# A change to a kernel

A Trainium2 kernel in raw Bass. Each change is traced through the code before it is run; then its result is given, and at the end why.

## The inputs

From the reference program:

~~~python
kernel_name = 'mk_gnn_resnorm_d1_gnn_r8_849a8b'
_drawn_inputs = setup_inputs
def setup_inputs(seed: int=0):
    np.random.seed(seed)
    _w = jnp.asarray
    def _rec_inputs():
        import jax
        import jax.numpy as jnp
        _gk = jax.random.key(seed)
        x = -0.0005121 + 1.001 * jax.random.normal(jax.random.fold_in(_gk, 1), (12500, 32), jnp.float32)
        src = jax.random.randint(jax.random.fold_in(_gk, 2), (400000,), 0, 12500, jnp.int32)
        dst = jax.random.randint(jax.random.fold_in(_gk, 3), (400000,), 0, 12500, jnp.int32)
        _o = jnp.argsort(dst, stable=True)
        src = src[_o]
        dst = dst[_o]
        edge_attr_32 = -9.77346e-05 + 0.999888 * jax.random.normal(jax.random.fold_in(_gk, 12), (400000, 32), jnp.float32)
        return (x, src, dst, edge_attr_32)
    x, src, dst, edge_attr_32 = _rec_inputs()
    def _L0_gnn_setup():
        import jax, jax.numpy as jnp
        import numpy as np
        N_NODES = 12500
        N_EDGES = 200000
        D = 32
        key = jax.random.key(seed)
        k1, k2, k3, k4, k5 = jax.random.split(key, 5)
        node_inputs = jax.random.normal(k1, (N_NODES, D), dtype=jnp.float32)
        edge_inputs = jax.random.normal(k2, (N_EDGES, D), dtype=jnp.float32)
        src = jax.random.randint(k3, (N_EDGES,), 0, N_NODES, dtype=jnp.int32)
        dst = jax.random.randint(k4, (N_EDGES,), 0, N_NODES, dtype=jnp.int32)
        lim = 1.0 / np.sqrt(D)
        W = jax.random.uniform(k5, (D, D), minval=-lim, maxval=lim, dtype=jnp.float32)
        b = jnp.zeros((D,), dtype=jnp.float32)
        eps = jnp.zeros((1,), dtype=jnp.float32)
        return {'node_inputs': node_inputs, 'edge_inputs': edge_inputs, 'src': src, 'dst': dst, 'W': W, 'b': b, 'eps': eps}
    _L0_gnn_all = _L0_gnn_setup()
    _L0_gnn_in = {k: v for k, v in _L0_gnn_all.items() if k in ('W', 'b', 'eps')}
    del _L0_gnn_all
    return {'x': x, 'src': src, 'dst': dst, 'edge_attr_32': edge_attr_32, 'L0_gnn_W': _L0_gnn_in['W'], 'L0_gnn_b': _L0_gnn_in['b'], 'L0_gnn_eps': _L0_gnn_in['eps']}
def setup_inputs(seed=0):
    import zlib
    import numpy as np
    out = dict(_drawn_inputs(seed))
    spreads = {'L0_gnn_b': (0.0, 0.708)}
    factors = {}
    for name, (base, spread) in spreads.items():
        noise = np.random.default_rng([zlib.crc32(name.encode()), seed]).standard_normal(out[name].shape)
        drawn = base * np.exp(spread * noise) if base else spread * noise
        out[name] = jnp.asarray(drawn.astype(out[name].dtype))
    for name, factor in factors.items():
        out[name] = (out[name] * factor).astype(out[name].dtype)
    return out
~~~

## The kernel

This version passes the check below. Parts that the changes do not touch are left out, as marked.

~~~python
import concourse.bass as bass
from concourse import mybir
from collections import namedtuple
from contextlib import ExitStack
Step = namedtuple("Step", "b slot use first last looks looks_on turns")
P = 128
PARTS = 3
FEATURES = 3
def gnn_kernel(nc, x, src, dst, edge, weight, bias, eps, out):
    F32, I32, BF16 = mybir.dt.float32, mybir.dt.int32, mybir.dt.bfloat16
    ALU, ACT, AX = mybir.AluOpType, mybir.ActivationFunctionType, mybir.AxisListType
    NODES, D = x.shape
    EDGES = src.shape[0]
    TILES = 23
    SHORT = EDGES // P % TILES
    BATCH, FIRST = P * TILES, P * SHORT
    BATCHES = (EDGES - FIRST) // BATCH + 1
    HALF = BATCHES // 2
    RING = 4
    PEEL = RING + 1
    LAST = (BATCHES - PEEL) % RING + RING
    ROUNDS = (BATCHES - PEEL - LAST) // RING
    ROW = TILES * D
    LOOK = 4
    POOLED = TILES - LOOK
    COLS = P * LOOK
    SIDE = P // D
    BLOCK = P * SIDE
    BLOCKS = -(-NODES // BLOCK)
    FULL = NODES // BLOCK
    REST = (NODES - FULL * BLOCK) // SIDE
    BY_ACT = 12
    BY_DVE = BLOCKS - BY_ACT
    AHEAD = 3
    WINDOW = 128
    WINDOWS = -(-NODES // WINDOW)
    PAD = (WINDOWS + 1) * WINDOW
    SUMS = PARTS * D
    MARK = 5
    MARKS = -(-TILES // MARK)
    SUM_EVERY, SIDE_AT, BACK_AT, SRC_AT = BLOCKS // MARKS, 6, 10, 18
    HIGH_AT, MID_AT, COPY_AT = 2, 7, 5
    MARK_AT, REST_AT, WINDOW_AT, LOW_AT = (3, 4, 6, 8, 9), 5, 7, 11
    NP = 125
    NT = NODES // NP
    TGROUP = 4
    OGROUP = 4
    ROUNDS_OUT = [(t, min(OGROUP, (NT - t) // SIDE)) for t in range(0, NT, OGROUP * SIDE)]
    LN_EPS = 1e-5
    ZRING = 4
    assert EDGES == FIRST + BATCH * (BATCHES - 1) and POOLED <= SHORT and BATCHES == 2 * HALF and HALF <= P
    assert NODES == NP * NT and NT % TGROUP == 0 and NT % SIDE == 0 and SUMS + D == P
    assert BLOCKS % MARKS == 0 and NODES % SIDE == 0
    by_act = [(i + 1) * BY_ACT // BLOCKS > i * BY_ACT // BLOCKS for i in range(BLOCKS)]
# ... lines 55 to 68 left out
    base_dram = nc.dram_tensor("base_dram", [1, BATCHES], F32, kind="Internal").ap()
    feat_dram = nc.dram_tensor("feat_dram", [BATCHES, FEATURES, COLS], BF16, kind="Internal").ap()
    ctx = ExitStack()
    with ctx:
        def sb(name, shape, dt=F32):
            return ctx.enter_context(nc.sbuf_tensor(name, shape, dt))
        def ps(name):
            return ctx.enter_context(nc.psum_tensor(name, [P, 512], F32))
        def sem(name):
            return ctx.enter_context(nc.semaphore(name))
# ... lines 79 to 84 left out
        win = [ps(f"win{s}") for s in range(2)]
        parts = sb("parts", [P, BLOCKS, PARTS, P], BF16)
        keys = sb("keys", [P, BLOCKS])
        minus_keys = sb("minus_keys", [P, BLOCKS])
        feat = [sb(f"feat{s}", [P, COLS], BF16) for s in range(2)]
        spread = sb("spread", [P, 2, P], BF16)
        look = sb("look", [P, BLOCKS, COLS], BF16)
        side_of = sb("side_of", [P, 1])
        side_sb = sb("side_sb", [P, COLS])
        picked_sb = sb("picked_sb", [P, COLS])
        fold = sb("fold", [P, D])
        key_sb = sb("key_sb", [P, COLS])
        src_ps = [ps(f"src_ps{s}") for s in range(2)]
        act_ps = ps("act_ps")
        found_ps = ps("found_ps")
        back_ps = ps("back_ps")
        aggX = sb("aggX", [P, PAD])
        x_sb = sb("x_sb", [NP, NT, D])
        rel = sb("rel", [P, BATCHES, TILES])
        dst_sb = rel[:, :, :].bitcast(I32)
        base_all = sb("base_all", [P, BATCHES])
        base_row = sb("base_row", [1, BATCHES], I32)
        span_row = sb("span_row", [1, BATCHES])
        span_max = sb("span_max", [1, 1], I32)
        wb = sb("wb", [P, D])
        bias_row = sb("bias_row", [1, SIDE, D])
        bias_col = sb("bias_col", [P, 1])
        one_one = sb("one_one", [1, 1])
        x_stage = sb("x_stage", [P, BLOCKS, P])
        zeros = sb("zeros", [P, 1])
        dst_b = aggX[0:HALF, 0:2 * BATCH].rearrange("p (s e) -> p s e", s=2).bitcast(I32)
# ... lines 116 to 119 left out
        dmin = sb("dmin", [HALF, 2])
        dmax = sb("dmax", [HALF, 2])
        base_i = sb("base_i", [HALF, 2], I32)
        span = sb("span", [HALF, 2])
# ... lines 124 to 138 left out
        lneps = sb("lneps", [NP, 1])
        iota = ps("iota")
        xT = win
        zT = src_ps + win
        z = [found_ps, back_ps, act_ps, iota]
        y_sb = x_sb
        var = sb("var", [NP, NT])
        rstd = sb("rstd", [NP, NT])
# ... lines 147 to 163 left out
        src_ready = sem("src_ready")
# ... lines 165 to 169 left out
        look_dve_ready = sem("look_dve_ready")
        look_used = sem("look_used")
        side_copied = sem("side_copied")
        picked = sem("picked")
        back_ready = sem("back_ready")
        dst_loaded = sem("dst_loaded")
        src_loaded = sem("src_loaded")
        x_loaded = sem("x_loaded")
        zeros_ready = sem("zeros_ready")
        aggX_cleared = sem("aggX_cleared")
        stage_cleared = sem("stage_cleared")
        bias_ready = sem("bias_ready")
        stage_loaded = sem("stage_loaded")
# ... lines 183 to 185 left out
        parts_ready = sem("parts_ready")
        feat_ready = sem("feat_ready")
        feat_written = sem("feat_written")
        bases_ready = sem("bases_ready")
        base_written = sem("base_written")
        base_rows_loaded = sem("base_rows_loaded")
        base_all_loaded = sem("base_all_loaded")
# ... lines 193 to 195 left out
        w_ready = sem("w_ready")
# ... lines 197 to 199 left out
        span_ready = sem("span_ready")
# ... lines 201 to 222 left out
        def batches(eng, step):
            def at(b, rounds):
                step(Step(b=rounds * RING + b, slot=b % RING, use=rounds + b // RING, first=b < RING, last=b == BATCHES - 1,
                          looks=b < BATCHES - 1, looks_on=b < BATCHES - 2, turns=rounds * (RING // 2) + b // 2))
            for b in range(PEEL):
                at(b, 0)
            with eng.Fori(0, ROUNDS) as i:
                for u in range(RING):
                    at(PEEL + u, i)
            for b in range(BATCHES - LAST, BATCHES):
                at(b, 0)
        def reaches(s, n):
            return not s.first or s.slot >= n
        def tiles_of(b):
            return SHORT if isinstance(b, int) and b == 0 else TILES
        def row_of(b):
            return (b - 1) % BATCHES if isinstance(b, int) else b - 1
        def messages(s, n):
            return msg[s][:, 0:n * D].rearrange("p (j f) -> p j f", f=D)
        def parts_of(s, n, part):
            return msg_parts[s % 2][:, 0:n, part, :]
        def wait_count(eng, semaphore, count):
            if not (isinstance(count, int) and count <= 0):
                eng.wait_ge(semaphore, count)
        aggX_v = aggX[:, 0:NODES].rearrange("f (p t) -> f t p", t=NT)
        def xT_group(g):
            return xT[g % 2][0:D, 0:TGROUP * NP].rearrange("f (t p) -> f t p", p=NP)
        def z_round(v, per):
            return v.rearrange("p (i r f) -> p i r f", i=per, f=D)
        def z_of(k):
            return z[k % ZRING][0:NP, 0:ROUNDS_OUT[k][1] * P]
        def sq_of(k):
            return sq[k % ZRING][0:NP, 0:ROUNDS_OUT[k][1] * P]
        def one(ap3, b):
            return ap3[bass.ds(b, 1), :, :].rearrange("o p f -> (o p) f")
        def feat_of(k):
            return feat_dram[bass.ds(k, 1), :, :].rearrange("o r c -> (o r) c")
        def load_rows(eng, to, values, in_rows, done):
            k = HALF // 16 * 16
            for s in range(2):
                eng.dma_start(to[0:k, s, :], in_rows[s * HALF:s * HALF + k, :]).then_inc(done, 16)
            eng.dma_start(to[k:HALF, 0, :], in_rows[k:HALF, :]).then_inc(done, 16)
            eng.dma_start(to[k:HALF - 1, 1, :], in_rows[HALF + k:BATCHES - 1, :]).then_inc(done, 16)
            eng.dma_start(to[HALF - 1:HALF, 1, :], values[0:BATCH].rearrange("(o e) -> o e", o=1)).then_inc(done, 16)
        @block.sync
        def _(sp):
            sp.dma_start(index[0][:, 0:SHORT], src_first).then_inc(index_loaded[0], 16)
            for b in range(1, RING):
                sp.dma_start(index[b][:, :], src_v[b - 1]).then_inc(index_loaded[b], 16)
            load_rows(sp, src_b, src, src_rows, src_loaded)
            sp.wait_ge(stage_cleared, 1)
            sp.dma_start(x_stage[:, 0:FULL, :], x_blocks).then_inc(stage_loaded, 16)
            sp.dma_start(x_stage[0:REST, FULL, :], x_rest).then_inc(stage_loaded, 16)
            sp.wait_ge(feat_ready, 1)
            sp.dma_start(feat_dram.rearrange("(s p) r c -> p s r c", s=2), feat_all[:, :, :, :]).then_inc(feat_written, 16)
            sp.wait_ge(feat_written, 16)
            sp.dma_start(feat[0][0:FEATURES, :], feat_of(0)).then_inc(feat_loaded[0], 16)
            sp.wait_ge(bases_ready, 1)
            for s in range(2):
                sp.dma_start(base_dram[:, s * HALF:(s + 1) * HALF].rearrange("o b -> b o"), dmin[:, s:s + 1]).then_inc(base_written, 16)
                sp.dma_start(base_row[0:1, s * HALF:(s + 1) * HALF], base_i[:, s:s + 1]).then_inc(base_rows_loaded, 16)
                sp.dma_start(span_row[0:1, s * HALF:(s + 1) * HALF], span[:, s:s + 1]).then_inc(base_rows_loaded, 16)
            sp.wait_ge(base_written, 32)
            sp.dma_start(base_all[:, :], base_dram.to_broadcast([P, BATCHES])).then_inc(base_all_loaded, 16)
            def load(s):
                if not s.first:
                    sp.wait_ge(rows_gathered[s.slot], s.use * (16 * POOLED))
                    sp.dma_start(index[s.slot][:, :], one(src_v, s.b - 1)).then_inc(index_loaded[s.slot], 16)
                    sp.wait_ge(msgs_ready, s.b - RING + 1)
                if s.first and s.slot == 0:
                    sp.dma_start(msg[0][:, 0:SHORT * D], edge_first).then_inc(edges_loaded[0], 16)
                else:
                    sp.dma_start(msg[s.slot][:, :], one(edge_v, s.b - 1)).then_inc(edges_loaded[s.slot], 16)
                if s.looks and not (s.first and s.slot == 0):
                    wait_count(sp, side_ready, s.b - 1)
                    sp.dma_start(feat[s.slot % 2][0:FEATURES, :], feat_of(s.b)).then_inc(feat_loaded[s.slot % 2], 16)
            batches(sp, load)
            sp.wait_ge(span_ready, 1)
            reach = sp.value_load(span_max[0:1, 0:1], min_val=0, max_val=NODES)
            with sp.If(reach >= WINDOW):
                sp.wait_ge(far_added, 1)
                sp.dma_start(index[0][:, 0:SHORT], src_first).then_inc(far_loaded, 16)
                sp.dma_start(msg[0][:, 0:SHORT * D], edge_first).then_inc(far_loaded, 16)
                with sp.Fori(0, BATCHES - 1) as row:
                    sp.wait_ge(far_added, row * WINDOWS + (WINDOWS + 1))
# ... lines 308 to 315 left out
        def _(pool):
            nc.gpsimd.iota(iota_sb[:, :], pattern=[[1, WINDOW]], base=0, channel_multiplier=0).then_inc(iota_ready, 1)
            nc.gpsimd.iota(keys_i[:, :], pattern=[[P, BLOCKS]], base=0, channel_multiplier=1).then_inc(iota_ready, 1)
            nc.gpsimd.iota(lane_i[:, :], pattern=[[0, 1]], base=0, channel_multiplier=1).then_inc(iota_ready, 1)
            def gather_tiles(slot, tiles, done):
                for j in tiles:
                    pool.indirect_dma_start(
                        rows[slot][:, j * D:(j + 1) * D], None, x,
                        bass.IndirectOffsetOnAxis(index[slot][:, j:j + 1], 0)).then_inc(done, 16)
            def gather(s):
                if not s.first:
                    pool.wait_ge(sums_ready, s.b - RING + 1)
                pool.wait_ge(index_loaded[s.slot], s.use * 16 + 16)
                pool.sem_inc(gathers_started, 1)
                if s.first and s.slot == 0:
                    gather_tiles(s.slot, range(POOLED, SHORT), first_gathered)
                gather_tiles(s.slot, range(POOLED), rows_gathered[s.slot])
# ... lines 333 to 343 left out
        def _(dve):
            steps = [0]
            def own(ins):
                steps[0] += 1
                ins.then_inc(setup_step, 1)
                dve.wait_ge(setup_step, steps[0])
            nc.vector.memset(zeros[:, :], 0.0).then_inc(zeros_ready, 1)
            nc.vector.memset(x_stage[:, FULL, :], 0.0).then_inc(stage_cleared, 1)
            nc.vector.memset(feat[0][:, :].bitcast(F32), 0.0)
            nc.vector.memset(feat[1][:, :].bitcast(F32), 0.0)
# ... lines 354 to 357 left out
            def split(v):
                return v.rearrange("b s (p j) -> b s p j", j=LOOK)
# ... lines 360 to 372 left out
            nc.vector.tensor_copy(iota[:, 0:WINDOW], iota_sb[:, :])
            nc.vector.tensor_scalar(ident[:, :], iota_sb[:, 0:P], lane[:, 0:1], None, ALU.is_equal).then_inc(ident_ready, 1)
            dve.wait_ge(ident_ready, 1)
            own(nc.vector.tensor_tensor(fold[:, :], ident[:, 0:D], ident[:, D:2 * D], ALU.add))
            for r in range(2, SIDE):
                own(nc.vector.tensor_tensor(fold[:, :], fold[:, :], ident[:, r * D:(r + 1) * D], ALU.add))
            own(nc.vector.scalar_tensor_tensor(key_rows[:, :], ident[:, 0:1], float(P), ident[:, 1:2], ALU.mult, ALU.add))
            nc.vector.tensor_copy(spread[:, 0, :], key_rows[:, :].to_broadcast([P, P]))
            nc.vector.tensor_copy(spread[:, 1, :], ident[:, 2:3].to_broadcast([P, P])).then_inc(spread_ready, 1)
            dve.wait_ge(dst_loaded, 16 * 5)
            nc.vector.tensor_reduce(dmin[:, :], dst_b, AX.X, ALU.min)
            own(nc.vector.tensor_reduce(dmax[:, :], dst_b, AX.X, ALU.max))
            nc.vector.tensor_copy(base_i[:, :], dmin[:, :])
            nc.vector.tensor_tensor(span[:, :], dmax[:, :], dmin[:, :], ALU.subtract).then_inc(bases_ready, 1)
            dve.wait_ge(stage_loaded, 32)
            for n in range(PARTS):
                done = nc.vector.tensor_copy(parts[:, :, n, :], x_stage[:, :, :])
                if n < PARTS - 1:
                    own(done)
                    own(nc.vector.tensor_tensor(x_stage[:, :, :], x_stage[:, :, :], parts[:, :, n, :], ALU.subtract))
                else:
                    done.then_inc(parts_ready, 1)
            dve.wait_ge(base_all_loaded, 48)
            bases = base_all[:, :].rearrange("p (b o) -> p b o", o=1)
            for some, n in (slice(0, BATCHES - 1), TILES), (slice(BATCHES - 1, BATCHES), SHORT):
                own(nc.vector.tensor_tensor(rel[:, some, 0:n], dst_sb[:, some, 0:n],
                                            bases[:, some, :].to_broadcast([P, some.stop - some.start, n]), ALU.subtract))
            dve.wait_ge(base_rows_loaded, 64)
            nc.vector.tensor_reduce(span_max[0:1, 0:1], span_row[0:1, :], AX.X, ALU.max).then_inc(span_ready, 1)
            dve.wait_ge(small_loaded, 32)
            nc.vector.tensor_scalar(scale[:, :], scale[:, :], 1.0, None, ALU.add)
            nc.vector.tensor_scalar(ident_c[SUMS:P, :], ident[SUMS:P, SUMS:P], 1.0 / D, None, ALU.subtract)
            own(nc.vector.tensor_reduce(bias_mean[:, :], bias_row[:, 0, :], AX.X, ALU.add))
            own(nc.vector.tensor_scalar(bias_mean[:, :], bias_mean[:, :], 1.0 / D, None, ALU.mult))
            nc.vector.tensor_scalar(bias_row[:, :, :], bias_row[:, :, :], bias_mean[:, 0:1], None, ALU.subtract).then_inc(bias_ready, 1)
            dve.wait_ge(w_ready, 2)
            nc.vector.tensor_copy(bias_col[:, :], back_ps[:, D:D + 1])
            own(nc.vector.tensor_reduce(w_mean[:, :], back_ps[:, 0:D], AX.X, ALU.add))
            own(nc.vector.tensor_scalar(w_mean[:, :], w_mean[:, :], 1.0 / D, None, ALU.mult))
            own(nc.vector.tensor_scalar(wb[:, :], back_ps[:, 0:D], w_mean[:, 0:1], None, ALU.subtract))
            nc.vector.scalar_tensor_tensor(wb[SUMS:P, :], wb[SUMS:P, :], scale[SUMS:P, 0:1], ident_c[SUMS:P, :],
                                           ALU.mult, ALU.add).then_inc(wb_ready, 1)
            def mark(slot2, which, tiles):
                shape = [P, tiles.stop - tiles.start, WINDOW]
                return nc.vector.tensor_tensor(
                    onehot[slot2][:, tiles, :], iota[:, 0:WINDOW].rearrange("p (o w) -> p o w", o=1).to_broadcast(shape),
                    which.to_broadcast(shape), ALU.is_equal)
            def mark_batch(b, slot, part):
                slot2, n = slot % 2, tiles_of(b)
                if part == 0:
                    wait_count(dve, win_ready, b - 1)
                tiles = slice(part * MARK, min((part + 1) * MARK, n))
                if tiles.start >= n:
                    return
                which = rel[:, bass.ds(row_of(b), 1), tiles].rearrange("p o j -> p (o j)").rearrange("p (j o) -> p j o", o=1)
                done = mark(slot2, which, tiles)
                if tiles.stop == n:
                    done.then_inc(onehot_ready, 1)
            def add_window(b, slot):
                base = dve.value_load(base_row[0:1, bass.ds(row_of(b), 1)], min_val=0, max_val=NODES - 1)
                dve.wait_ge(win_ready, b + 1)
                if isinstance(b, int) and b == 0:
                    dve.wait_ge(aggX_cleared, 1)
                wait_count(dve, win_added, b)
                at = aggX[0:SUMS, bass.ds(base, WINDOW)]
                nc.vector.tensor_tensor(at, at, win[slot % 2][0:SUMS, 0:WINDOW], ALU.add).then_inc(win_added, 1)
            def add_rows(s):
                dve.wait_ge(rows_gathered[s.slot], s.use * (16 * POOLED) + 16 * POOLED)
                dve.wait_ge(edges_loaded[s.slot], s.use * 16 + 16)
                to, of = msg[s.slot], rows[s.slot]
                if s.first and s.slot == 0:
                    dve.wait_ge(first_gathered, 16 * (SHORT - POOLED))
                    all_of = slice(0, SHORT * D)
                    nc.vector.tensor_tensor(to[:, all_of], of[:, all_of], to[:, all_of], ALU.add).then_inc(sums_ready, 1)
                else:
                    got, looked_up = slice(0, POOLED * D), slice(POOLED * D, ROW)
                    nc.vector.tensor_tensor(to[:, got], of[:, got], to[:, got], ALU.add).then_inc(sums_step, 1)
                    dve.wait_ge(back_ready, s.b)
                    dve.wait_ge(sums_step, s.b)
                    nc.vector.tensor_tensor(to[:, looked_up], back_ps[:, 0:LOOK * D], to[:, looked_up], ALU.add).then_inc(sums_ready, 1)
            def rest(slot, n, done):
                nc.vector.scalar_tensor_tensor(messages(slot, n), messages(slot, n), 0.0, parts_of(slot, n, 0),
                                               ALU.max, ALU.subtract).then_inc(done, 1)
            def rest_of(b, slot):
                dve.wait_ge(high_ready, b + 1)
                rest(slot, tiles_of(b), rest_ready)
            def low(slot, n, done):
                nc.vector.tensor_tensor(parts_of(slot, n, 2), messages(slot, n), parts_of(slot, n, 1), ALU.subtract).then_inc(done, 1)
            def low_of(b, slot):
                dve.wait_ge(mid_ready, b + 1)
                low(slot, tiles_of(b), msgs_ready)
            def look_up(k, slot2, i):
                bl = dve_blocks[i]
                dve.wait_ge(src_ready, k + 1)
                wait_count(dve, look_used, (k - 1) * BLOCKS + bl + 1)
                nc.vector.tensor_scalar(look[:, bl, :], src_ps[slot2][:, :], keys[:, bl:bl + 1], None,
                                        ALU.is_equal).then_inc(look_dve_ready, 1)
            def pick(s):
                dve.wait_ge(side_copied, s.b + 1)
                dve.wait_ge(look_used, s.b * BLOCKS + BLOCKS)
                wait_count(dve, back_ready, s.b)
                nc.vector.scalar_tensor_tensor(picked_sb[:, :], side_sb[:, :], side_of[:, 0:1], found_ps[:, :],
                                               ALU.is_equal, ALU.mult).then_inc(picked, 1)
            def batch(s):
                if s.first and s.slot == 0:
                    for i in range(AHEAD):
                        look_up(0, 0, i)
                if s.looks:
                    for i in range(AHEAD, BY_DVE):
                        look_up(s.b, s.slot % 2, i)
                        if reaches(s, 1):
                            if i in MARK_AT:
                                mark_batch(s.b - 1, s.slot - 1, MARK_AT.index(i))
                            if i == REST_AT:
                                rest_of(s.b - 1, (s.slot - 1) % RING)
                            if i == LOW_AT:
                                low_of(s.b - 1, (s.slot - 1) % RING)
                        if i == WINDOW_AT and reaches(s, 3):
                            add_window(s.b - 3, s.slot - 3)
                    if s.looks_on:
                        for i in range(AHEAD):
                            look_up(s.b + 1, (s.slot + 1) % 2, i)
                    pick(s)
                    add_rows(s)
                else:
                    for part in range(MARKS):
                        mark_batch(s.b - 1, s.slot - 1, part)
                    rest_of(s.b - 1, (s.slot - 1) % RING)
                    add_window(s.b - 3, s.slot - 3)
                    low_of(s.b - 1, (s.slot - 1) % RING)
                    for part in range(MARKS):
                        mark_batch(s.b, s.slot, part)
                    add_window(s.b - 2, s.slot - 2)
                    add_window(s.b - 1, s.slot - 1)
                    add_rows(s)
                    rest_of(s.b, s.slot)
                    low_of(s.b, s.slot)
                    add_window(s.b, s.slot)
            batches(dve, batch)
            dve.wait_ge(span_ready, 1)
            reach = dve.value_load(span_max[0:1, 0:1], min_val=0, max_val=NODES)
            dve.wait_ge(win_added, BATCHES)
            with dve.If(reach >= WINDOW):
                nc.vector.memset(far[:, :], 0.0).then_inc(far_added, 1)
                def add_far(b, n):
                    relb = rel[:, bass.ds(row_of(b), 1), 0:n].rearrange("p o j -> p (o j)")
                    far_n = far[:, 0:n]
                    dve.wait_ge(far_gathered, row_of(b) * (16 * TILES) + 16 * (SHORT + TILES) if n == TILES else 16 * SHORT)
                    dve.wait_ge(far_loaded, b * 32 + 32)
                    nc.vector.tensor_tensor(msg[0][:, 0:n * D], rows[0][:, 0:n * D], msg[0][:, 0:n * D], ALU.add).then_inc(far_sums, 1)
# ... lines 523 to 544 left out
            for k in range(len(ROUNDS_OUT) + 1):
                if k < len(ROUNDS_OUT):
                    t0, per = ROUNDS_OUT[k]
                    dve.wait_ge(sq_ready, k + 1)
                    nc.vector.tensor_reduce(var[:, t0:t0 + per * SIDE].rearrange("p (i r) -> p i r", i=per),
                                            z_round(sq_of(k), per), AX.X, ALU.add).then_inc(var_ready, 1)
                if k >= 1:
                    t0, per = ROUNDS_OUT[k - 1]
                    t = slice(t0, t0 + per * SIDE)
                    dve.wait_ge(std_ready, k)
                    nc.vector.reciprocal(rstd[:, t], rstd[:, t]).then_inc(rstd_ready, 1)
                    dve.wait_ge(rstd_ready, k)
                    nc.vector.tensor_tensor(
# ... lines 558 to 561 left out
        def _(act):
            act.dma_start(x_sb[:, :, :], x_v).then_inc(x_loaded, 16)
            load_rows(act, dst_b, dst, dst_rows, dst_loaded)
            for r in range(P // D):
                act.dma_start(w_rep[:, r * D:(r + 1) * D], weight).then_inc(weights_loaded, 16)
            act.dma_start(scale[:, :], eps.rearrange("(a b) -> a b", a=1).to_broadcast([P, 1])).then_inc(small_loaded, 16)
            act.dma_start(bias_row[:, :, :], bias.rearrange("(a o f) -> a o f", a=1, o=1).to_broadcast([1, SIDE, D])).then_inc(small_loaded, 16)
            act.dma_start(dst_sb[:, 0:BATCHES - 1, :], dst_v).then_inc(base_all_loaded, 16)
            act.dma_start(dst_sb[:, BATCHES - 1, 0:SHORT], dst_first).then_inc(base_all_loaded, 16)
            for g in range(NT // TGROUP):
                act.wait_ge(xT_ready, g + 1)
                nc.scalar.copy(aggX_v[SUMS:P, g * TGROUP:(g + 1) * TGROUP, :], xT_group(g)).then_inc(x_copied, 1)
            act.wait_ge(zeros_ready, 1)
            act.wait_ge(bases_ready, 1)
            nc.scalar.copy(aggX[0:SUMS, :], zeros[0:SUMS, :].to_broadcast([SUMS, PAD])).then_inc(aggX_cleared, 1)
            def high_of(b, slot):
                act.wait_ge(sums_ready, b + 1)
                wait_count(act, win_ready, b - 1)
                nc.scalar.activation(parts_of(slot, tiles_of(b), 0), messages(slot, tiles_of(b)), ACT.Relu).then_inc(high_ready, 1)
            def mid_of(b, slot):
                act.wait_ge(rest_ready, b + 1)
                nc.scalar.copy(parts_of(slot, tiles_of(b), 1), messages(slot, tiles_of(b))).then_inc(mid_ready, 1)
            def square(s, i):
                bl = act_blocks[i]
                wait_count(act, look_used, (s.b - 1) * BLOCKS + bl + 1)
                nc.scalar.activation(look[:, bl, :], key_sb[:, :], ACT.Square, bias=minus_keys[:, bl:bl + 1]).then_inc(squared, 1)
            def mark(s, i):
                bl = act_blocks[i]
                act.wait_ge(squared, s.b * BY_ACT + i + 1)
                nc.scalar.activation(look[:, bl, :], look[:, bl, :], ACT.Relu, scale=-2.0, bias=1.0).then_inc(look_act_ready, 1)
            def batch(s):
                if s.looks:
                    act.wait_ge(keys_ready, s.b + 1)
                    nc.scalar.copy(key_sb[:, :], act_ps[:, :]).then_inc(keys_copied, 1)
                    act.wait_ge(keys_copied, s.b + 1)
                    square(s, 0)
                    for i in range(BY_ACT):
                        if i + 1 < BY_ACT:
                            square(s, i + 1)
                        mark(s, i)
                        if i == HIGH_AT and reaches(s, 1):
                            high_of(s.b - 1, (s.slot - 1) % RING)
                        if i == MID_AT and reaches(s, 1):
                            mid_of(s.b - 1, (s.slot - 1) % RING)
                        if i == COPY_AT:
                            act.wait_ge(side_ready, s.b + 1)
                            wait_count(act, picked, s.b)
                            nc.scalar.copy(side_sb[:, :], act_ps[:, :]).then_inc(side_copied, 1)
                else:
                    high_of(s.b - 1, (s.slot - 1) % RING)
                    mid_of(s.b - 1, (s.slot - 1) % RING)
                    high_of(s.b, s.slot)
                    mid_of(s.b, s.slot)
            batches(act, batch)
            act.wait_ge(span_ready, 1)
            reach = act.value_load(span_max[0:1, 0:1], min_val=0, max_val=NODES)
            with act.If(reach >= WINDOW):
                def split_far(b, n):
                    act.wait_ge(far_sums, b + 1)
                    nc.scalar.activation(parts_of(0, n, 0), messages(0, n), ACT.Relu).then_inc(far_high, 1)
                    act.wait_ge(far_rest, b + 1)
                    nc.scalar.copy(parts_of(0, n, 1), messages(0, n)).then_inc(far_mid, 1)
                split_far(0, SHORT)
                with act.Fori(0, BATCHES - 1) as row:
                    split_far(row + 1, TILES)
            rounds = len(ROUNDS_OUT)
            for k in range(rounds + 2):
                if k < rounds:
                    cols = ROUNDS_OUT[k][1] * NP
                    act.wait_ge(zT_ready, k + 1)
                    if k >= ZRING:
                        act.wait_ge(z_ready, k - ZRING + 1)
                    nc.scalar.activation(zT_sb[k % ZRING][:, 0:cols], zT[k % ZRING][:, 0:cols], ACT.Identity, bias=bias_col[:, 0:1]).then_inc(zT_copied, 1)
                if 1 <= k <= rounds:
                    act.wait_ge(z_ready, k)
# ... lines 637 to 639 left out
                if k >= 2:
                    t0, per = ROUNDS_OUT[k - 2]
                    t = slice(t0, t0 + per * SIDE)
                    act.wait_ge(var_ready, k - 1)
                    nc.scalar.activation(rstd[:, t], var[:, t], ACT.Sqrt, bias=lneps[:, 0:1], scale=1.0 / D).then_inc(std_ready, 1)
        @block.tensor
        def _(pe):
            pe.wait_ge(ident_ready, 1)
            pe.wait_ge(weights_loaded, 16 * (P // D))
            nc.tensor.matmul(back_ps[:, 0:D], w_rep[:, :], ident[0:D, 0:D], start=True, stop=True).then_inc(w_ready, 1)
            pe.wait_ge(x_loaded, 16)
            for g in range(NT // TGROUP):
                if g >= 2:
                    pe.wait_ge(x_copied, g - 1)
                for t in range(TGROUP):
                    last = nc.tensor.transpose(xT[g % 2][0:D, t * NP:(t + 1) * NP], x_sb[:, g * TGROUP + t, :],
                                               ident[0:NP, 0:NP])
                last.then_inc(xT_ready, 1)
            pe.wait_ge(bias_ready, 1)
            nc.tensor.matmul(back_ps[:, D:D + 1], bias_row[:, :, :].rearrange("o r f -> o (r f)"), one_one[:, :], start=True, stop=True).then_inc(w_ready, 1)
            def sum_tiles(slot2, tiles, n):
                for j in tiles:
                    last = nc.tensor.matmul(win[slot2][0:SUMS, 0:WINDOW], msg_parts[slot2][:, j, :, :].rearrange("p n f -> p (n f)"),
                                            onehot[slot2][:, j, :], start=(j == 0), stop=(j == n - 1))
                return last
            def sum_batch(b, slot, part):
                if part == 0:
                    wait_count(pe, win_added, b - 1)
                    pe.wait_ge(onehot_ready, b + 1)
                    pe.wait_ge(msgs_ready, b + 1)
                n = tiles_of(b)
                tiles = range(part * MARK, min((part + 1) * MARK, n))
                if tiles.start >= n:
                    return
                last = sum_tiles(slot % 2, tiles, n)
                if tiles.stop == n:
                    last.then_inc(win_ready, 1)
            def turn_back(s):
                pe.wait_ge(picked, s.b)
                pe.wait_ge(sums_ready, s.b)
                picked_v = picked_sb[:, :].rearrange("r (p j) -> r j p", j=LOOK)
                for j in range(LOOK):
                    last = nc.tensor.matmul(back_ps[:, j * D:(j + 1) * D], picked_v[:, j, :], fold[:, :], start=True, stop=True)
                last.then_inc(back_ready, 1)
            def spread_keys(k, slot2, turns):
                pe.wait_ge(feat_loaded[slot2], turns * 16 + 16)
                nc.tensor.matmul(src_ps[slot2][:, :], spread[:, 0, :], feat[slot2][:, :], start=True, stop=True).then_inc(src_ready, 1)
                wait_count(pe, side_copied, k)
                nc.tensor.matmul(act_ps[:, :], spread[:, 0, :], feat[slot2][:, :], start=True, stop=True).then_inc(keys_ready, 1)
            def look_up(s):
                a = d = 0
                for bl in range(BLOCKS):
                    if bl % SUM_EVERY == 0 and reaches(s, 2):
                        sum_batch(s.b - 2, (s.slot - 2) % RING, bl // SUM_EVERY)
                    if bl == BACK_AT and reaches(s, 1):
                        turn_back(s)
                    if bl == SIDE_AT:
                        pe.wait_ge(keys_copied, s.b + 1)
                        nc.tensor.matmul(act_ps[:, :], spread[:, 1, :], feat[s.slot % 2][:, :], start=True, stop=True).then_inc(side_ready, 1)
                    if bl == SRC_AT and s.looks_on:
                        spread_keys(s.b + 1, (s.slot + 1) % 2, s.turns + s.slot % 2)
                    if bl == 0:
                        wait_count(pe, picked, s.b)
                    if by_act[bl]:
                        a += 1
                        pe.wait_ge(look_act_ready, s.b * BY_ACT + a)
                    else:
                        d += 1
                        pe.wait_ge(look_dve_ready, s.b * BY_DVE + d)
                    for n in range(PARTS):
                        last = nc.tensor.matmul(found_ps[:, :], parts[:, bl, n, :], look[:, bl, :],
                                                start=(bl == 0 and n == 0), stop=(bl == BLOCKS - 1 and n == PARTS - 1))
                    last.then_inc(look_used, 1)
            def batch(s):
                if s.first and s.slot == 0:
                    pe.wait_ge(spread_ready, 1)
                    spread_keys(0, 0, 0)
                    pe.wait_ge(parts_ready, 1)
                    pe.wait_ge(wb_ready, 1)
                    pe.wait_ge(x_copied, NT // TGROUP)
                if s.looks:
                    look_up(s)
                else:
                    turn_back(s)
                    for b in range(BATCHES - 3, BATCHES):
                        for part in range(MARKS):
                            sum_batch(b, b % RING, part)
            batches(pe, batch)
            pe.wait_ge(span_ready, 1)
            reach = pe.value_load(span_max[0:1, 0:1], min_val=0, max_val=NODES)
            with pe.If(reach >= WINDOW):
                def sum_far(b, n):
                    with pe.Fori(0, WINDOWS) as w:
                        pe.wait_ge(far_msgs, b + 1)
                        pe.wait_ge(far_added, b * WINDOWS + w + 1)
                        pe.wait_ge(far_onehot, b * WINDOWS + w + 1)
                        sum_tiles(0, range(n), n).then_inc(far_win, 1)
# ... lines 737 to 757 left out
def kernel(x, src, dst, edge_attr_32, L0_gnn_W, L0_gnn_b, L0_gnn_eps):
# ... lines 759 to 765 left out
    args = [nc.dram_tensor(n, a.shape, mb.dt.from_np(a.dtype), kind="ExternalInput").ap() for n, a in arrays.items()]
    out = nc.dram_tensor("out", list(x.shape), mb.dt.float32, kind="ExternalOutput").ap()
# ... lines 768 to 771 left out
~~~

## The check

Each version is built for the chip and then run in the instruction-level simulator with its race detector on. The run must end, and the outputs must be finite and agree with the reference within bounds. A version can fail by a data race, a semaphore race, a deadlock, NaN or inf, wrong values, a read of memory that it has not written, or a refusal by the build. The simulator fills memory that was never written with NaN and refuses most reads of bytes that still belong to an earlier tile.

## Change 1, to the kernel above

~~~diff
--- before.py
+++ after.py
@@ -38,8 +38,9 @@
     SUMS = PARTS * D
     MARK = 5
     MARKS = -(-TILES // MARK)
-    SUM_EVERY, SIDE_AT, BACK_AT, SRC_AT = BLOCKS // MARKS, 6, 10, 18
+    SUM_EVERY, SIDE_AT, BACK_AT, SRC_AT = BLOCKS // MARKS, 6, 10, 22
     HIGH_AT, MID_AT, COPY_AT = 2, 7, 5
+    CLEARS = 4
     MARK_AT, REST_AT, WINDOW_AT, LOW_AT = (3, 4, 6, 8, 9), 5, 7, 11
     NP = 125
     NT = NODES // NP
@@ -48,7 +49,7 @@
     ROUNDS_OUT = [(t, min(OGROUP, (NT - t) // SIDE)) for t in range(0, NT, OGROUP * SIDE)]
     LN_EPS = 1e-5
     ZRING = 4
-    assert EDGES == FIRST + BATCH * (BATCHES - 1) and POOLED <= SHORT and BATCHES == 2 * HALF and HALF <= P
+    assert EDGES == FIRST + BATCH * (BATCHES - 1) and POOLED <= SHORT and PAD % CLEARS == 0 and 3 * CLEARS <= BY_ACT and BATCHES == 2 * HALF and HALF <= P
     assert NODES == NP * NT and NT % TGROUP == 0 and NT % SIDE == 0 and SUMS + D == P
     assert BLOCKS % MARKS == 0 and NODES % SIDE == 0
     by_act = [(i + 1) * BY_ACT // BLOCKS > i * BY_ACT // BLOCKS for i in range(BLOCKS)]
@@ -94,9 +95,9 @@
         picked_sb = sb("picked_sb", [P, COLS])
         fold = sb("fold", [P, D])
         key_sb = sb("key_sb", [P, COLS])
-        src_ps = [ps(f"src_ps{s}") for s in range(2)]
+        src_ps = ps("src_ps")
         act_ps = ps("act_ps")
-        found_ps = ps("found_ps")
+        found_ps = [ps(f"found_ps{s}") for s in range(2)]
         back_ps = ps("back_ps")
         aggX = sb("aggX", [P, PAD])
         x_sb = sb("x_sb", [NP, NT, D])
@@ -139,8 +140,8 @@
         lneps = sb("lneps", [NP, 1])
         iota = ps("iota")
         xT = win
-        zT = src_ps + win
-        z = [found_ps, back_ps, act_ps, iota]
+        zT = win + [src_ps, iota]
+        z = found_ps + [back_ps, act_ps]
         y_sb = x_sb
         var = sb("var", [NP, NT])
         rstd = sb("rstd", [NP, NT])
@@ -379,26 +380,6 @@
             own(nc.vector.scalar_tensor_tensor(key_rows[:, :], ident[:, 0:1], float(P), ident[:, 1:2], ALU.mult, ALU.add))
             nc.vector.tensor_copy(spread[:, 0, :], key_rows[:, :].to_broadcast([P, P]))
             nc.vector.tensor_copy(spread[:, 1, :], ident[:, 2:3].to_broadcast([P, P])).then_inc(spread_ready, 1)
-            dve.wait_ge(dst_loaded, 16 * 5)
-            nc.vector.tensor_reduce(dmin[:, :], dst_b, AX.X, ALU.min)
-            own(nc.vector.tensor_reduce(dmax[:, :], dst_b, AX.X, ALU.max))
-            nc.vector.tensor_copy(base_i[:, :], dmin[:, :])
-            nc.vector.tensor_tensor(span[:, :], dmax[:, :], dmin[:, :], ALU.subtract).then_inc(bases_ready, 1)
-            dve.wait_ge(stage_loaded, 32)
-            for n in range(PARTS):
-                done = nc.vector.tensor_copy(parts[:, :, n, :], x_stage[:, :, :])
-                if n < PARTS - 1:
-                    own(done)
-                    own(nc.vector.tensor_tensor(x_stage[:, :, :], x_stage[:, :, :], parts[:, :, n, :], ALU.subtract))
-                else:
-                    done.then_inc(parts_ready, 1)
-            dve.wait_ge(base_all_loaded, 48)
-            bases = base_all[:, :].rearrange("p (b o) -> p b o", o=1)
-            for some, n in (slice(0, BATCHES - 1), TILES), (slice(BATCHES - 1, BATCHES), SHORT):
-                own(nc.vector.tensor_tensor(rel[:, some, 0:n], dst_sb[:, some, 0:n],
-                                            bases[:, some, :].to_broadcast([P, some.stop - some.start, n]), ALU.subtract))
-            dve.wait_ge(base_rows_loaded, 64)
-            nc.vector.tensor_reduce(span_max[0:1, 0:1], span_row[0:1, :], AX.X, ALU.max).then_inc(span_ready, 1)
             dve.wait_ge(small_loaded, 32)
             nc.vector.tensor_scalar(scale[:, :], scale[:, :], 1.0, None, ALU.add)
             nc.vector.tensor_scalar(ident_c[SUMS:P, :], ident[SUMS:P, SUMS:P], 1.0 / D, None, ALU.subtract)
@@ -412,6 +393,28 @@
             own(nc.vector.tensor_scalar(wb[:, :], back_ps[:, 0:D], w_mean[:, 0:1], None, ALU.subtract))
             nc.vector.scalar_tensor_tensor(wb[SUMS:P, :], wb[SUMS:P, :], scale[SUMS:P, 0:1], ident_c[SUMS:P, :],
                                            ALU.mult, ALU.add).then_inc(wb_ready, 1)
+            dve.wait_ge(stage_loaded, 32)
+            for n in range(PARTS):
+                done = nc.vector.tensor_copy(parts[:, :, n, :], x_stage[:, :, :])
+                if n < PARTS - 1:
+                    own(done)
+                    own(nc.vector.tensor_tensor(x_stage[:, :, :], x_stage[:, :, :], parts[:, :, n, :], ALU.subtract))
+                else:
+                    done.then_inc(parts_ready, 1)
+            def find_bases():
+                dve.wait_ge(dst_loaded, 16 * 5)
+                nc.vector.tensor_reduce(dmin[:, :], dst_b, AX.X, ALU.min)
+                own(nc.vector.tensor_reduce(dmax[:, :], dst_b, AX.X, ALU.max))
+                nc.vector.tensor_copy(base_i[:, :], dmin[:, :])
+                nc.vector.tensor_tensor(span[:, :], dmax[:, :], dmin[:, :], ALU.subtract).then_inc(bases_ready, 1)
+            def place_edges():
+                dve.wait_ge(base_all_loaded, 48)
+                bases = base_all[:, :].rearrange("p (b o) -> p b o", o=1)
+                for some, n in (slice(0, BATCHES - 1), TILES), (slice(BATCHES - 1, BATCHES), SHORT):
+                    own(nc.vector.tensor_tensor(rel[:, some, 0:n], dst_sb[:, some, 0:n],
+                                                bases[:, some, :].to_broadcast([P, some.stop - some.start, n]), ALU.subtract))
+                dve.wait_ge(base_rows_loaded, 64)
+                nc.vector.tensor_reduce(span_max[0:1, 0:1], span_row[0:1, :], AX.X, ALU.max).then_inc(span_ready, 1)
             def mark(slot2, which, tiles):
                 shape = [P, tiles.stop - tiles.start, WINDOW]
                 return nc.vector.tensor_tensor(
@@ -432,7 +435,7 @@
                 base = dve.value_load(base_row[0:1, bass.ds(row_of(b), 1)], min_val=0, max_val=NODES - 1)
                 dve.wait_ge(win_ready, b + 1)
                 if isinstance(b, int) and b == 0:
-                    dve.wait_ge(aggX_cleared, 1)
+                    dve.wait_ge(aggX_cleared, CLEARS)
                 wait_count(dve, win_added, b)
                 at = aggX[0:SUMS, bass.ds(base, WINDOW)]
                 nc.vector.tensor_tensor(at, at, win[slot % 2][0:SUMS, 0:WINDOW], ALU.add).then_inc(win_added, 1)
@@ -461,25 +464,26 @@
             def low_of(b, slot):
                 dve.wait_ge(mid_ready, b + 1)
                 low(slot, tiles_of(b), msgs_ready)
-            def look_up(k, slot2, i):
+            def look_up(k, i):
                 bl = dve_blocks[i]
                 dve.wait_ge(src_ready, k + 1)
                 wait_count(dve, look_used, (k - 1) * BLOCKS + bl + 1)
-                nc.vector.tensor_scalar(look[:, bl, :], src_ps[slot2][:, :], keys[:, bl:bl + 1], None,
+                nc.vector.tensor_scalar(look[:, bl, :], src_ps[:, :], keys[:, bl:bl + 1], None,
                                         ALU.is_equal).then_inc(look_dve_ready, 1)
             def pick(s):
                 dve.wait_ge(side_copied, s.b + 1)
                 dve.wait_ge(look_used, s.b * BLOCKS + BLOCKS)
                 wait_count(dve, back_ready, s.b)
-                nc.vector.scalar_tensor_tensor(picked_sb[:, :], side_sb[:, :], side_of[:, 0:1], found_ps[:, :],
+                nc.vector.scalar_tensor_tensor(picked_sb[:, :], side_sb[:, :], side_of[:, 0:1], found_ps[s.slot % 2][:, :],
                                                ALU.is_equal, ALU.mult).then_inc(picked, 1)
             def batch(s):
                 if s.first and s.slot == 0:
+                    add_rows(s)
                     for i in range(AHEAD):
-                        look_up(0, 0, i)
+                        look_up(0, i)
                 if s.looks:
                     for i in range(AHEAD, BY_DVE):
-                        look_up(s.b, s.slot % 2, i)
+                        look_up(s.b, i)
                         if reaches(s, 1):
                             if i in MARK_AT:
                                 mark_batch(s.b - 1, s.slot - 1, MARK_AT.index(i))
@@ -489,11 +493,16 @@
                                 low_of(s.b - 1, (s.slot - 1) % RING)
                         if i == WINDOW_AT and reaches(s, 3):
                             add_window(s.b - 3, s.slot - 3)
+                    if s.first and s.slot == 0:
+                        find_bases()
                     if s.looks_on:
                         for i in range(AHEAD):
-                            look_up(s.b + 1, (s.slot + 1) % 2, i)
+                            look_up(s.b + 1, i)
                     pick(s)
-                    add_rows(s)
+                    if s.first and s.slot == 0:
+                        place_edges()
+                    else:
+                        add_rows(s)
                 else:
                     for part in range(MARKS):
                         mark_batch(s.b - 1, s.slot - 1, part)
@@ -571,9 +580,12 @@
             for g in range(NT // TGROUP):
                 act.wait_ge(xT_ready, g + 1)
                 nc.scalar.copy(aggX_v[SUMS:P, g * TGROUP:(g + 1) * TGROUP, :], xT_group(g)).then_inc(x_copied, 1)
-            act.wait_ge(zeros_ready, 1)
-            act.wait_ge(bases_ready, 1)
-            nc.scalar.copy(aggX[0:SUMS, :], zeros[0:SUMS, :].to_broadcast([SUMS, PAD])).then_inc(aggX_cleared, 1)
+            def clear_sums(part):
+                if part == 0:
+                    act.wait_ge(zeros_ready, 1)
+                    act.wait_ge(bases_ready, 1)
+                n = PAD // CLEARS
+                nc.scalar.copy(aggX[0:SUMS, part * n:(part + 1) * n], zeros[0:SUMS, :].to_broadcast([SUMS, n])).then_inc(aggX_cleared, 1)
             def high_of(b, slot):
                 act.wait_ge(sums_ready, b + 1)
                 wait_count(act, win_ready, b - 1)
@@ -599,6 +611,8 @@
                         if i + 1 < BY_ACT:
                             square(s, i + 1)
                         mark(s, i)
+                        if s.first and s.slot == 1 and i % 3 == 1 and i // 3 < CLEARS:
+                            clear_sums(i // 3)
                         if i == HIGH_AT and reaches(s, 1):
                             high_of(s.b - 1, (s.slot - 1) % RING)
                         if i == MID_AT and reaches(s, 1):
@@ -610,6 +624,7 @@
                 else:
                     high_of(s.b - 1, (s.slot - 1) % RING)
                     mid_of(s.b - 1, (s.slot - 1) % RING)
+                    nc.scalar.activation(rstd[:, 0:1], lneps[:, :], ACT.Sqrt)
                     high_of(s.b, s.slot)
                     mid_of(s.b, s.slot)
             batches(act, batch)
@@ -647,6 +662,8 @@
             pe.wait_ge(ident_ready, 1)
             pe.wait_ge(weights_loaded, 16 * (P // D))
             nc.tensor.matmul(back_ps[:, 0:D], w_rep[:, :], ident[0:D, 0:D], start=True, stop=True).then_inc(w_ready, 1)
+            pe.wait_ge(bias_ready, 1)
+            nc.tensor.matmul(back_ps[:, D:D + 1], bias_row[:, :, :].rearrange("o r f -> o (r f)"), one_one[:, :], start=True, stop=True).then_inc(w_ready, 1)
             pe.wait_ge(x_loaded, 16)
             for g in range(NT // TGROUP):
                 if g >= 2:
@@ -655,8 +672,6 @@
                     last = nc.tensor.transpose(xT[g % 2][0:D, t * NP:(t + 1) * NP], x_sb[:, g * TGROUP + t, :],
                                                ident[0:NP, 0:NP])
                 last.then_inc(xT_ready, 1)
-            pe.wait_ge(bias_ready, 1)
-            nc.tensor.matmul(back_ps[:, D:D + 1], bias_row[:, :, :].rearrange("o r f -> o (r f)"), one_one[:, :], start=True, stop=True).then_inc(w_ready, 1)
             def sum_tiles(slot2, tiles, n):
                 for j in tiles:
                     last = nc.tensor.matmul(win[slot2][0:SUMS, 0:WINDOW], msg_parts[slot2][:, j, :, :].rearrange("p n f -> p (n f)"),
@@ -683,7 +698,8 @@
                 last.then_inc(back_ready, 1)
             def spread_keys(k, slot2, turns):
                 pe.wait_ge(feat_loaded[slot2], turns * 16 + 16)
-                nc.tensor.matmul(src_ps[slot2][:, :], spread[:, 0, :], feat[slot2][:, :], start=True, stop=True).then_inc(src_ready, 1)
+                wait_count(pe, look_dve_ready, k * BY_DVE)
+                nc.tensor.matmul(src_ps[:, :], spread[:, 0, :], feat[slot2][:, :], start=True, stop=True).then_inc(src_ready, 1)
                 wait_count(pe, side_copied, k)
                 nc.tensor.matmul(act_ps[:, :], spread[:, 0, :], feat[slot2][:, :], start=True, stop=True).then_inc(keys_ready, 1)
             def look_up(s):
@@ -699,7 +715,7 @@
                     if bl == SRC_AT and s.looks_on:
                         spread_keys(s.b + 1, (s.slot + 1) % 2, s.turns + s.slot % 2)
                     if bl == 0:
-                        wait_count(pe, picked, s.b)
+                        wait_count(pe, picked, s.b - 1)
                     if by_act[bl]:
                         a += 1
                         pe.wait_ge(look_act_ready, s.b * BY_ACT + a)
@@ -707,7 +723,7 @@
                         d += 1
                         pe.wait_ge(look_dve_ready, s.b * BY_DVE + d)
                     for n in range(PARTS):
-                        last = nc.tensor.matmul(found_ps[:, :], parts[:, bl, n, :], look[:, bl, :],
+                        last = nc.tensor.matmul(found_ps[s.slot % 2][:, :], parts[:, bl, n, :], look[:, bl, :],
                                                 start=(bl == 0 and n == 0), stop=(bl == BLOCKS - 1 and n == PARTS - 1))
                     last.then_inc(look_used, 1)
             def batch(s):
~~~

### Trace

1. The diff, hunk by hunk.
- Constants: `SRC_AT` goes from 18 to 22, and `CLEARS = 4` is new.
- Assert: adds `PAD % CLEARS == 0 and 3 * CLEARS <= BY_ACT`.
- PSUM: `src_ps` goes from two banks to one, `found_ps` from one to two.
- `zT` and `z` are regrouped over win, src_ps, iota, found_ps, back_ps and act_ps.
- Vector setup: base finding, the parts split, the rel subtraction and the span max are removed. Parts returns after the `wb` work; the others become `find_bases` and `place_edges`.
- `add_window`: waits for `aggX_cleared` at CLEARS.
- `look_up` and `pick`: new bank names.
- Vector `batch`: `add_rows(s)` comes first in batch 0, `find_bases()` after the look-ups of batch 0, and `place_edges()` after `pick`.
- Scalar: the clear is cut in four and moved into batch 1; a Sqrt into `rstd[:, 0:1]` is added in the last batch.
- Tensor: the bias matmul moves before the transposes; `spread_keys` gains a `look_dve_ready` wait; the `picked` wait drops by one; matmuls write `found_ps[s.slot % 2]`.
- The sync block has no hunk.

2. Numbers. EDGES // P = 3125 and 3125 % 23 = 20, so SHORT = 20. BATCH = 2944, FIRST = 2560, BATCHES = 397440 / 2944 + 1 = 136, HALF = 68. LAST = 131 % 4 + 4 = 7 and ROUNDS = 124 / 4 = 31. BLOCKS = 25, BY_DVE = 13. PAD = 99 * 128 = 12672, and 12672 / 4 = 3168, so both assert terms hold (12 <= 12).

3. PSUM banks. Before: win 2, src 2, act, found, back, iota = 8. After: win 2, src 1, act, found 2, back, iota = 8. `zT` has win0, win1, src_ps, iota; `z` has found0, found1, back, act. All eight are distinct and each list has ZRING = 4 entries.

4. Does one `src_ps` bank get overwritten while VectorE reads it? `spread_keys(k)` now has `wait_count(pe, look_dve_ready, k * BY_DVE)`. For k = 1 it waits for 13, which are all look-ups of batch 0; for k = 50 it waits for 650. The next batch's look-ups wait for `src_ready` at k + 1. At bl 22 of batch b, VectorE must have issued its 13 look-ups of batch b. The last of them needs `look_used` of the previous batch only. The interleaved `low_of(b-1)` waits for ACT work on b-1, and `mark_batch(b-1)` waits for `win_ready` at b-2, which the previous batch's sums supply. No cycle arises there.

5. Does `found_ps` hold? Batch b writes bank b % 2 after `picked` reaches b - 1, which means batches 0..b-2 have been picked. Batch b-2 is the last user of that bank, so the relaxed count is the right one. `pick` reads after `look_used` reaches 25b + 25. Slot parity equals b parity, since RING is even and PEEL + u = 5 + u gives slot (5 + u) % 4.

6. Bias matmul. PE waits for `bias_ready`, VectorE produces it after `small_loaded` with no PE dependency, and then waits for `w_ready` at 2. The ACT queue issues its small DMAs before its xT copies. This closes. The bank `back_ps` is next written in `turn_back(1)`, after PE batch 0's `wb_ready` wait.

7. Moved work: which waits go with it? `find_bases` produces `bases_ready`. Its consumers are SP (`sp.wait_ge(bases_ready, 1)`) and ACT in `clear_sums(0)`. Formerly VectorE reached it in setup, its own wait being `dst_loaded`, which the ACT queue's loads supply. Now VectorE must first pass through the start of batch 0. The question is whether everything VectorE waits for on that path can arrive while SP stands at `bases_ready`.

8. SP's program order is: index loads, `load_rows(sp, src_b, ...)`, x_stage loads, wait `feat_ready`, the `feat_dram` write, `feat_of(0)` into feat[0], then `sp.wait_ge(bases_ready, 1)`. Only after that come the base DMAs, the `base_written` wait, the `base_all` load and finally `batches(sp, load)`. The edge rows are loaded inside `load`: `sp.dma_start(msg[0][:, 0:SHORT * D], edge_first).then_inc(edges_loaded[0], 16)`. So `edges_loaded[0]` is still 0 while SP waits.

9. VectorE's order: setup ends with `parts_ready`, which needs `stage_loaded` at 32, already issued by SP. Then `batches(dve, batch)` calls batch 0: `if s.first and s.slot == 0: add_rows(s)`. In `add_rows`, with use = 0: `dve.wait_ge(rows_gathered[0], 304)` is met by Pool, whose index load came early. Next is `dve.wait_ge(edges_loaded[s.slot], s.use * 16 + 16)`, that is `edges_loaded[0] >= 16`.

10. Can anything else raise `edges_loaded[0]`? The printed increments on it are the two in `load`, both behind `bases_ready` in SP. The far path uses `far_loaded`. The omitted lines are unchanged; an additional early 16 would have let the old `add_rows(0)` pass its wait before its own load, so none is plausible. An earlier `bases_ready` is not available either: its sole printed increment is on the `span` subtract, now inside `find_bases`.

11. The cycle follows. VectorE waits for `edges_loaded[0] >= 16`; SP would issue that DMA only after `bases_ready >= 1`; VectorE would raise `bases_ready` only in `find_bases()`, which stands after `add_rows(s)` and after the ten remaining look-ups of batch 0. The wait sits in VectorE's stream ahead of `find_bases`, and VectorE's queue is strict FIFO in the Trainium skill's ScalarE/VectorE/GpSimdE queue statement, so nothing passes it. ACT then stalls on look-ups or on `bases_ready`, and PE on `look_dve_ready` at bl 0 or soon after.

12. Remaining places, briefly. `feat[1]` for `spread_keys(1)` is also loaded behind `bases_ready`, but VectorE's look-ups of batch 0 need only feat[0], so that one alone would not close a cycle. `place_edges` precedes `mark_batch(0)` in VectorE order, so `rel` would be ready. The clears at i = 1, 4, 7, 10 touch aggX partitions 0..95, and `dst_b` at partitions 0..67 has been read by then through `bases_ready`; `add_window(0)` waits for 4. The Sqrt into `rstd[:, 0:1]` is overwritten later by ACT itself. The write of `lneps` is not in the printed lines. None of these is reached before the stall.

13. Weighing. The wait cycle between VectorE and SP is certain on every schedule, and comes before any batch finishes. No race or wrong value found competes with it. Everything before the stall matches the old ordering or closes above. The forecast is that the run stops in a deadlock with SP at `bases_ready` and VectorE at `edges_loaded[0]`.

Verdict before the run: it deadlocks (chance of passing: 3 in 100).

### Result

The version deadlocked.

~~~text
DeadlockException: Deadlock detected!
simulate(): machine quiescent with 52 timeline(s) still parked — deadlock:
  core 0 I-1523: parked on SemWait { wait: SyncWait { sync_type: semaphore, id: 104, ant_name: Some("edges_loaded0"), wait_mode: sem_ge_imm, wait_value: Some(16), wait_reg: None }, receive_overhead_ns: 11 }
  core 0 I-3239: parked on SemWait { wait: SyncWait { sync_type: semaphore, id: 128, ant_name: Some("side_ready"), wait_mode: sem_ge_imm, wait_value: Some(1), wait_reg: None }, receive_overhead_ns: 8 }
[cut]
~~~

## Trying a fix

Step 11 names the cycle: `edges_loaded0` parked at 16 is VectorE's `add_rows(0)`; `side_ready` at 1 is ScalarE starved behind it, and the message is cut there. The repair must issue the `edge_first` load before SP's `bases_ready` wait, which keeps both VectorE moves intact.

~~~diff
--- before.py
+++ after.py
@@ -279,4 +279,5 @@
             sp.wait_ge(feat_written, 16)
             sp.dma_start(feat[0][0:FEATURES, :], feat_of(0)).then_inc(feat_loaded[0], 16)
+            sp.dma_start(msg[0][:, 0:SHORT * D], edge_first).then_inc(edges_loaded[0], 16)
             sp.wait_ge(bases_ready, 1)
             for s in range(2):
@@ -291,7 +292,5 @@
                     sp.dma_start(index[s.slot][:, :], one(src_v, s.b - 1)).then_inc(index_loaded[s.slot], 16)
                     sp.wait_ge(msgs_ready, s.b - RING + 1)
-                if s.first and s.slot == 0:
-                    sp.dma_start(msg[0][:, 0:SHORT * D], edge_first).then_inc(edges_loaded[0], 16)
-                else:
+                if not (s.first and s.slot == 0):
                     sp.dma_start(msg[s.slot][:, :], one(edge_v, s.b - 1)).then_inc(edges_loaded[s.slot], 16)
                 if s.looks and not (s.first and s.slot == 0):
~~~

`edges_loaded[0]` now reaches 16 without `bases_ready`, so VectorE passes `add_rows(0)`, finishes batch 0's look-ups from `feat[0]` and reaches `find_bases()`. The load is moved, not doubled, so later counts hold. `feat[1]` follows in time for `spread_keys(1)`. The risks are a left-out alias of `msg[0]`, though the load still follows `feat_written`, and a hidden hazard in the closing rounds with their regrouped banks. Passing is likely. Chance of passing: 86 in 100.

The patched version passed the check.

The pass confirms that the early load ends the wait cycle; the patched version was not run on a chip. The patch cures the fault: the load is moved once and adds no wait. "must issue the `edge_first` load" is too strong: `find_bases()` put before `add_rows(s)` in batch 0 would also break the cycle, at the cost of the order the change wanted. The edge rows of batch 1 and `feat[1]` still queue behind `bases_ready`, as before the change.

## Why change 1 failed

A wait is safe only if what raises its semaphore can be issued without the waiting engine's own later work. Before the change VectorE raised `bases_ready` in setup, after `dst_loaded` and before it waited for any edge rows, so SP's order was safe. A chip would hang too: the waits are the code's own semaphore waits, and the Trainium skill on debugging hangs names unsatisfiable waits as a cause.

The trace in hindsight. The forecast was right. Steps 8 to 11 decided it. One side remark in step 11 is false: ScalarE stalls neither on look-ups nor on `bases_ready`. In batch 0 its `look_used` waits are skipped and `clear_sums(0)` comes only in batch 1, so it stops at `act.wait_ge(side_ready, s.b + 1)`. The cycle does not depend on this. Recounted: SHORT 20, BATCHES 136, ROUNDS 31, PAD 12672, the 304 of `rows_gathered` (16 * 19), and `look_dve_ready` 13 and 650 all agree with the code. Step 10 inferred that left-out lines hold no early increment of `edges_loaded[0]`; the message confirms it stayed below its count. The pass of the patched version settles, for the simulator, the doubts closed in steps 4, 5 and 12 on the single `src_ps`, the two `found_ps` banks and the cut clear. The trace named no second fault, and none showed once the cycle was gone.

To carry over. When work that raises a semaphore is moved later in one engine's program, list each queue that waits on it and what that queue issues only afterwards; if the mover now needs any of that before the increment, directly or through another engine, the two wait on each other for ever.
